# A change to a kernel

A Trainium2 kernel in raw Bass. Each change is traced through the code before it is run; then its result is given, and at the end why.

## The inputs

The reference program's inputs, by name, type and shape:

~~~text
L0_attn_x: float32 [4, 1024, 128]
L0_attn_wq: float32 [128, 128]
L0_attn_wk: float32 [128, 128]
L0_attn_wv: float32 [128, 128]
L0_attn_wo_w: float32 [128, 128]
L0_attn_wo_b: float32 [128]
L0_ffn_gate_w: float32 [128, 8]
L0_ffn_gate_b: float32 [8]
L0_ffn_w1: float32 [8, 128, 512]
L0_ffn_b1: float32 [8, 512]
L0_ffn_w2: float32 [8, 512, 128]
L0_ffn_b2: float32 [8, 128]
L1_attn_Wq: float32 [128, 128]
L1_attn_Wk: float32 [128, 128]
L1_attn_Wv: float32 [128, 128]
L1_attn_Wo: float32 [128, 128]
L1_ffn_w_gate: float32 [352, 128]
L1_ffn_w_up: float32 [352, 128]
L1_ffn_w_down: float32 [128, 352]
~~~

## The kernel

This version passes the check below. Parts that the changes do not touch are left out, as marked.

~~~python
import math
from contextlib import ExitStack
import concourse.bass as bass
from concourse import mybir
P = 128
HALF = 512
TH = HALF // P
DK = 8
G = 4
NG = 4
T = 8
NH = 2
E, FC = 8, 4
BLK = 16
STEPS = [[(0, g, qh, kt) for g in range(NG) for qh in range(NH) for kt in range(T)],
         [(1, g, qh, kt) for g in range(NG) for qh in range(NH) for kt in range(TH * (qh + 1))]]
QUADS = [[(layer, g, qt, kh) for g in range(NG) for qt in range(T)
          for kh in range(NH if layer == 0 else 1 + qt // TH)] for layer in range(2)]
QPG = [len(q) // NG for q in QUADS]
UNITS = [(e, th, fc) for e in range(E) for th in range(NH) for fc in range(FC)]
EARLY = QPG[0] + 6
class Plan:
    def __init__(self, a, b, ahead, quad_slots, lead=0, gap=0, unit_slots=0, ahead_at=0, free_at=0):
        self.a, self.b, self.ahead = a, b, ahead
        self.slots = []
        steps = [None] * lead + (STEPS[0] if a else []) + (STEPS[1] if b else []) + [None] * gap
        for i, s in enumerate(steps):
            self.slot(i)["step"] = s
        quads = ((QUADS[0][EARLY:] if a else []) + (QUADS[1] if b else [])
                 + (QUADS[0][:EARLY] if ahead else []))
        assert len(quads) == len(quad_slots)
        if a:
            for u in range(len(UNITS)):
                i = u * unit_slots // len(UNITS)
                self.slot(i)["m1"].append(("unit", u))
                self.slot(i + 1)["y"] = u
        for q, i in zip(quads, quad_slots):
            self.slot(i)["quad"] = q
            layer, g, qt, kh = q
            if qt == T - 1 and kh == NH - 1:
                self.slot(i)["combine"] = (layer, g)
                self.put(i + 1, ("mtr", layer, g))
        n = None
        for i, s in enumerate(steps):
            if s is None:
                continue
            layer, g, qh, kt = s
            self.slot(i + 1)["pv"] = s
            if kt == (T if layer == 0 else TH * (qh + 1)) - 1:
                self.slot(i + 1)["out"] = (layer, g, qh)
                at = self.put(i + 2, ("fin", layer, g, qh))
                if g == NG - 1 and qh == NH - 1:
                    at = max(self.put(at + 1, ("of", layer, i_)) for i_ in range(NH))
                    for i_ in range(NH):
                        self.put(at + 1, ("fp", layer, i_))
        if b:
            self.prepare(1, 0, 0)
        if ahead:
            self.prepare(0, ahead_at, free_at)
        self.number()
    def slot(self, i):
        while len(self.slots) <= i:
            self.slots.append(dict(step=None, pv=None, out=None, quad=None, combine=None, y=None,
                                   m1=[], m2=[], dve=[], sp=[]))
        return self.slots[i]
    def put(self, i, event):
        while True:
            s = self.slot(i)
            if event[0] in ("fin", "mtr") or len(s["m1"]) + len(s["m2"]) < 2:
                s["m2"].append(event)
                return i
            i += 1
    def prepare(self, layer, at, free):
        self.slot(at)["dve"].append(("stat", layer))
        self.slot(at + 1)["dve"].append(("norm", layer))
        i = at + 1
        for h in range(NH):
            i = self.put(i + 1, ("xT", layer, h))
        first = i
        for q in range(2):
            for h in range(NH):
                for part in (("a", "b") if layer == 0 else ("",)):
                    i = self.put(i + 1 if part != "b" else i, ("pj", layer, q, h, part))
                self.slot(i + 1)["dve"].append(("parts", layer, q, h))
            self.slot(i + 2)["sp"].append(("store", layer, q))
        self.slot(max(i + 3, free))["sp"].append(("load", layer))
        if layer == 0:
            i = self.put(i + 1, ("lg",))
            for k in range(3):
                self.slot(i + 1 + k)["dve"].append(("gates", k))
            i2 = max(i + 3, free + 5)
            for h in range(NH):
                i2 = self.put(i2 + 1, ("cT", h))
        i = max(i, free)
        for h in range(NH):
            i = self.put(i + 1, ("v", layer, h))
        if layer == 1:
            for h in range(NH):
                j = first + 2 + 3 * h
                self.slot(j)["dve"].append(("xq1", h))
                self.slot(j + 1)["dve"].append(("xq2", h))
                i = self.put(max(i, j + 1) + 1, ("xqT", h))
            for t in range(T):
                i = self.put(i + 1, ("gu", t, 0))
                i = self.put(i + 1, ("gu", t, 1))
                self.slot(i)["dve"].append(("q1", t))
                self.slot(i + 1)["dve"].append(("q2", t))
                i = self.put(i + 2, ("turn", t))
                j = self.put(i + 1, ("down", t))
                i = max(i, j) if len(self.slots) < 100 else i + 1
    def number(self):
        self.misc, self.steps, self.quads, self.outs, self.fins, self.mtrs = {}, {}, {}, {}, {}, {}
        self.combines, self.parts, self.masks, self.at = {}, {}, {}, {}
        for i, s in enumerate(self.slots):
            for e in s["m1"] + s["m2"] + s["dve"] + s["sp"]:
                self.at[e] = i
            for e in s["m1"] + s["m2"]:
                self.misc[e] = len(self.misc)
                if e[0] == "fin":
                    self.fins[e[1:]] = len(self.fins)
                if e[0] == "mtr":
                    self.mtrs[e[1:]] = len(self.mtrs)
            for d, key in ((self.steps, "step"), (self.quads, "quad"), (self.outs, "out"), (self.combines, "combine")):
                if s[key] is not None:
                    d[s[key]] = len(d)
            if s["step"] is not None and s["step"][0] == 1 and s["step"][3] // TH == s["step"][2]:
                self.masks[s["step"]] = len(self.masks)
            for e in s["dve"]:
                if e[0] == "parts":
                    self.parts[e[1:]] = len(self.parts)
MAIN = list(range(len(QUADS[0]) - EARLY + len(QUADS[1])))
PRE = Plan(False, False, True, quad_slots=list(range(22, 22 + EARLY)))
FIRST = Plan(True, False, True, quad_slots=MAIN[:len(QUADS[0]) - EARLY] + list(range(74, 74 + EARLY)), gap=34,
             unit_slots=90, ahead_at=48, free_at=66)
MID = Plan(True, True, True, quad_slots=MAIN + list(range(90, 90 + EARLY)), unit_slots=106, ahead_at=66, free_at=68)
NEAR = Plan(True, True, False, quad_slots=MAIN, unit_slots=106)
LAST = Plan(False, True, False, quad_slots=list(range(13, 13 + 48)), lead=28)
def two_layer_block(nc, x, wqa0, wqb0, wka0, wkb0, wv0, wo0, gate_w, gate_b, w1, b1, w2, b2wo,
                    wq1, wk1, wv1, wo1, wg, wu, wd, rope_c, rope_s, ident_d, diag_d, expert_d, out,
                    scratch):
    f32, bf16, u32 = mybir.dt.float32, mybir.dt.bfloat16, mybir.dt.uint32
    f32, bf16, u32 = mybir.dt.float32, mybir.dt.bfloat16, mybir.dt.uint32
    ALU, ACT, X = mybir.AluOpType, mybir.ActivationFunctionType, mybir.AxisListType.X
    B, S, D = x.shape
    H = NG * G
    F = w1.shape[2]
    F1 = wg.shape[0]
    FH = F1 // 2
    FC1 = -(-F1 // P)
    FL = F1 - (FC1 - 1) * P
    SCALE = 1.0 / math.sqrt(DK)
    EPS = 1e-5
    VW = 16
    OW = 32
    MROW = 6 * DK
    ROWS = MROW + 2
    NEG = -1e30
    ctx = ExitStack()
    with ctx:
        def sb(name, shape, dt=f32):
            return ctx.enter_context(nc.sbuf_tensor(name, shape, dt))
        def ps(name, width):
            return ctx.enter_context(nc.psum_tensor(name, [P, width], f32))
        batch_sems = []
        def sem(name, body=True):
            s = ctx.enter_context(nc.semaphore(name))
            if body:
                batch_sems.append(s)
            return s
        names = ["wqa0", "wqb0", "wka0", "wkb0", "wv0", "wo0", "wq1", "wk1", "wv1", "wo1"]
        W = {n: sb("s_" + n, [P, D]) for n in names}
# ... lines 172 to 179 left out
        expert = sb("expert", [P, E])
# ... lines 181 to 186 left out
        x_in = sb("x_in", [P, T, D])
        x_a = sb("x_a", [P, T, D])
        x_b = sb("x_b", [P, T, D])
        xn = sb("xn", [P, T, D])
        xnT = sb("xnT", [P, S])
        xnT_a = sb("xnT_a", [P, S])
        stats = sb("stats", [P, T, 6])
        mv = sb("mv", [P, T, 2])
        var = sb("var", [P, T])
        rstd = sb("rstd", [P, T])
# ... lines 197 to 199 left out
        QX = [sb(f"QX{i}", [P, H // 2, S], bf16) for i in range(2)]
        KX = [sb(f"KX{i}", [P, H // 2, S], bf16) for i in range(2)]
        VX = [sb(f"VX{i}", [P, T, H * VW]) for i in range(2)]
        PR = sb("PR", [P, 2, G * HALF])
# ... lines 204 to 212 left out
        logit = sb("logit", [P, T, E])
        top = sb("top", [P, T, 8])
        topi = sb("topi", [P, T, 8], u32)
        topf = sb("topf", [P, T, 2])
        dv = sb("dv", [P, T])
        ev = sb("ev", [P, T])
        ev1 = sb("ev1", [P, T])
        p1 = sb("p1", [P, T])
        p2 = sb("p2", [P, T])
        hit1 = sb("hit1", [P, T, E])
        hit2 = sb("hit2", [P, T, E])
        cw = sb("cw", [P, T, E])
        cw_n = sb("cw_n", [P, T, E + 1])
        cT = sb("cT", [E + 1, S])
        th = sb("th", [P, FH])
        hs = sb("hs", [P, F1])
        yq = sb("yq", [P, HALF])
        bq = sb("bq", [P, HALF])
        hq = sb("hq", [P, F1])
        NB = (2 * FC1 * D + F1) // BLK
        am = sb("am", [P, NB])
        sc = sb("sc", [P, NB])
        ri = sb("ri", [P, NB])
        xqT = sb("xqT", [P, S])
# ... lines 237 to 245 left out
        s_wq = sem("s_wq", False)
# ... lines 247 to 249 left out
        s_x = sem("s_x")
# ... lines 251 to 254 left out
        s_var = sem("s_var")
        s_rstd = sem("s_rstd")
        s_xn = sem("s_xn")
# ... lines 258 to 264 left out
        s_dv = sem("s_dv")
        s_ev = sem("s_ev")
        s_cw = sem("s_cw")
# ... lines 268 to 276 left out
        s_mb = sem("s_mb")
# ... lines 278 to 281 left out
        s_hq = sem("s_hq")
        s_xq = sem("s_xq")
        s_dve = sem("s_dve")
        def operand(t, h, lo, hi, rows):
            r = 64 * (h % 2)
            return t[r:r + rows, h // 2, lo:hi]
# ... lines 288 to 291 left out
        PARTS = ((0, 0, 1, 1, 0, 2), (0, 1, 0, 1, 2, 0))
        o_up, o_dn, o_end = FC1 * D, 2 * FC1 * D, 2 * FC1 * D + F1
        PRf = PR[:, :, :].rearrange("p a n -> p (a n)")
        raw, raw_y, raw_b = PRf[:, 0:o_end], PRf[:, o_end:2 * o_end], PRf[:, 2 * o_end:3 * o_end]
# ... lines 296 to 304 left out
        def expert_load(e):
            return ((w1r[:, e % 2, :], w1[e]), (w2r[:, e % 2, :, :], w2[e].rearrange("(c p) d -> p c d", p=P)))
        loads += [*expert_load(0), *expert_load(1)]
        LOADED = 16 * len(loads)
        def copy(dst, src):
            return nc.scalar.activation(dst, src, ACT.Copy)
        def mm(dst, lhsT, rhs, start=True, stop=True, **kw):
            return nc.tensor.matmul(dst, lhsT, rhs, start=start, stop=stop, **kw)
        def turn(dst, src):
            return nc.tensor.transpose(dst, src, ident[0:src.shape[0], 0:src.shape[0]])
        v = nc.vector
        links, dve_sem = [0], [s_dve0]
        def link(ins):
            links[0] += 1
            ins.then_inc(dve_sem[0], 1)
            nc.vector.wait_ge(dve_sem[0], links[0])
        def fp4_head(src, y, bb, n):
            nb = n // BLK
            blocks = lambda t: t.rearrange("p (n k) -> p n k", k=BLK)
            wide = lambda t: t[:, 0:nb].rearrange("p (n o) -> p n o", o=1).to_broadcast([P, nb, BLK])
            link(v.tensor_reduce(am[:, 0:nb], blocks(src), axis=X, op=ALU.max, apply_absolute_value=True))
            link(v.tensor_scalar(sc[:, 0:nb], am[:, 0:nb], 1.0 / 6.0, 1e-12, ALU.mult, ALU.max))
            link(v.reciprocal(ri[:, 0:nb], sc[:, 0:nb]))
            link(v.scalar_tensor_tensor(blocks(y), blocks(src), 1.0 - 2.0 ** -22, wide(ri), ALU.mult, ALU.mult))
            link(v.tensor_scalar(bb.bitcast(u32), y.bitcast(u32), 0x7FFFFFFF, None, ALU.bitwise_and))
            link(v.tensor_scalar(bb, bb, 1.0, None, ALU.max))
        def fp4_tail(y, bb, dd, n):
            nb = n // BLK
            K = 2.0 ** 22 + 1.0
            M = 1.5 * 2.0 ** 22
            blocks = lambda t: t.rearrange("p (n k) -> p n k", k=BLK)
            wide = lambda t: t[:, 0:nb].rearrange("p (n o) -> p n o", o=1).to_broadcast([P, nb, BLK])
            link(v.scalar_tensor_tensor(dd, bb, K, bb, ALU.mult, ALU.subtract))
            link(v.scalar_tensor_tensor(bb, bb, K, dd, ALU.mult, ALU.subtract))
            link(v.tensor_scalar(y, y, -1.0, 1.0, ALU.max, ALU.min))
            link(v.tensor_scalar(y, y, M, M, ALU.add, ALU.subtract))
            link(v.tensor_tensor(y, y, bb, ALU.mult))
            return v.tensor_tensor(blocks(dd), blocks(y), wide(sc), ALU.mult)
        with nc.Block() as block:
            @block.sync
            def _(sp):
                sp.wait_ge(s_clr, 1)
                for dst, src in loads:
                    sp.dma_start(dst, src).then_inc(s_w, 16)
            @block.gpsimd
            def _(pool):
                nc.gpsimd.memset(raw, 0.0).then_inc(s_clr, 1)
                nc.gpsimd.memset(minus_half[:, :], -0.5).then_inc(s_pre, 1)
                nc.gpsimd.memset(cw_n[:, :, :], 1.0).then_inc(s_pre, 1)
                for i in range(2):
                    nc.gpsimd.memset(VX[i][:, :, :], 0.0).then_inc(s_pre, 1)
                    nc.gpsimd.memset(KX[i][:, :, :], 1.0).then_inc(s_pre, 1)
                nc.gpsimd.memset(mparts[1][:, :, :], NEG).then_inc(s_pre, 1)
                pool.wait_ge(s_pre, 7)
                for i in range(2):
                    ones = VX[i][:, :, :].rearrange("p t (h w) -> p (t h) w", w=VW)[:, :, DK:DK + 1]
                    nc.gpsimd.memset(ones, 1.0).then_inc(s_pre, 1)
            @block.scalar
            def _(act):
                act.wait_ge(s_wt, 1)
                copy(wgT[:, :], pE[:, 0:F1]).then_inc(s_we, 1)
                act.wait_ge(s_wt, 2)
                copy(wuT[:, :], pM[:, 0:F1]).then_inc(s_we, 1)
                act.wait_ge(s_wt, 3)
                copy(wdT[:, 0:FC1 - 1, :], pO[:, 0:(FC1 - 1) * P]).then_inc(s_we, 1)
                copy(wdT[0:FL, FC1 - 1, :], pO[0:FL, (FC1 - 1) * P:FC1 * P]).then_inc(s_we, 1)
                act.wait_ge(s_w, LOADED)
                act.wait_ge(s_pre, 9)
            @block.tensor
            def _(pe):
                pe.wait_ge(s_w, LOADED)
                pe.wait_ge(s_wq, 1)
                for o, dst in ((0, pE), (o_up, pM)):
                    for c in range(FC1):
                        n = min(P, F1 - P * c)
                        last = turn(dst[:, P * c:P * c + n], raw[0:n, o + D * c:o + D * c + D])
                    last.then_inc(s_wt, 1)
                for c in range(FC1):
                    n = min(P, F1 - P * c)
                    last = turn(pO[0:n, P * c:P * c + P], raw[:, o_dn + P * c:o_dn + P * c + n])
                last.then_inc(s_wt, 1)
                pe.wait_ge(s_we, 4)
                pe.wait_ge(s_pre, 9)
            @block.vector
            def _(dve):
                dve.wait_ge(s_w, LOADED)
                fp4_head(raw, raw_y, raw_b, o_end)
                fp4_tail(raw_y, raw_b, raw, o_end).then_inc(s_wq, 1)
                dve.wait_ge(s_we, 4)
                link(v.memset(pO[:, :], 0.0))
                dve.wait_ge(s_pre, 9)
        def body(plan, x_next, out_prev):
            misc, fills = plan.misc, len(plan.misc)
            n_a = len(STEPS[0]) if plan.a else 0
# ... lines 399 to 401 left out
            for k, key in enumerate(plan.mtrs):
                group[key] = k
            def filled(e):
                return misc[e] + 1
            def read(e):
                return misc[e] + 1
            def events(s):
                return [(misc[e], e) for e in s["m2"]]
            with nc.Block() as block:
                @block.sync
                def _(sp):
                    if plan.ahead:
                        if plan.a:
                            sp.wait_ge(s_xc, 1)
                        sp.dma_start(x_in[:, :, :], x_next).then_inc(s_x, 16)
                    for s in plan.slots:
                        for e in s["sp"]:
                            layer = e[1]
                            if e[0] == "store":
                                q = e[2]
                                sp.wait_ge(s_hi, plan.parts[layer, q, NH - 1] + 1)
                                sp.wait_ge(s_mid, plan.parts[layer, q, NH - 1] + 1)
                                sp.wait_ge(s_lo, plan.parts[layer, q, NH - 1] + 1)
                                sp.dma_start(scratch[layer, q].rearrange("a f n -> f a n"),
                                             parts[:, q, :, :]).then_inc(s_scr, 16)
# ... lines 427 to 510 left out
                def _(act):
# ... lines 512 to 528 left out
                    for i, s in enumerate(plan.slots):
# ... lines 530 to 558 left out
                        for k, e in events(s):
# ... lines 560 to 562 left out
                            if e[0] == "pj" and e[1] == 1:
                                _, layer, q, h, _ = e
                                act.wait_ge(s_mb, k + 1)
                                copy(parts[:, q, 0, HALF * h:HALF * h + HALF], pX[:, :]).then_inc(s_hi, 1)
                            if e[0] == "v":
                                act.wait_ge(s_mb, k + 1)
                                _, layer, h = e
                                if layer == 0 and plan.a:
# ... lines 571 to 573 left out
                            if e[0] == "cT":
                                act.wait_ge(s_mb, k + 1)
                                copy(cT[:, HALF * e[1]:HALF * e[1] + HALF], pX[0:E + 1, :]).then_inc(s_mf, 1)
                            if e[0] == "xqT":
                                act.wait_ge(s_mb, k + 1)
                                copy(xqT[:, HALF * e[1]:HALF * e[1] + HALF], pX[:, :]).then_inc(s_mf, 1)
                            if e[0] == "gu":
                                act.wait_ge(s_mb, k + 1)
                                nc.scalar.activation(th[:, :], pX[:, 0:FH], ACT.Tanh, scale=0.5).then_inc(s_th, 1)
                            if e[0] == "turn":
                                act.wait_ge(s_mb, k + 1)
                                copy(hqT[:, 0:FC1 - 1, :], pX[:, 0:(FC1 - 1) * P])
                                copy(hqT[0:FL, FC1 - 1, :], pX[0:FL, (FC1 - 1) * P:FC1 * P]).then_inc(s_mf, 1)
                            if e[0] == "of":
                                act.wait_ge(s_mb, k + 1)
                                copy(ofT[:, HALF * e[2]:HALF * e[2] + HALF], pX[:, :]).then_inc(s_mf, 1)
                        for e in s["dve"]:
                            if e[0] == "parts" and e[1] == 0:
                                _, layer, q, h = e
                                n = plan.parts[layer, q, h]
                                act.wait_ge(s_rem, n + 1 - (2 * NH if plan.b else 0))
                                copy(parts[:, q, 1, HALF * h:HALF * h + HALF], rb[:, n % 2, :]).then_inc(s_mid, 1)
                            if e == ("gates", 1):
                                act.wait_ge(s_dv, 1)
                                nc.scalar.activation(ev[:, :], dv[:, :], ACT.Exp).then_inc(s_ev, 1)
                @block.tensor
                def _(pe):
                    def score(s, j):
                        layer, g, qh, kt = s["step"]
                        n = plan.steps[s["step"]]
                        off = 0 if layer == 0 else max(0, P * (kt - TH * qh))
                        h, k = G * g + j, 4 * n + j
                        if k >= 3:
                            pe.wait_ge(s_ex, k - 2)
                        bank = HALF * (k % 3)
                        mm(pE[:, bank + off:bank + HALF], operand(KX[layer], h, P * kt, P * kt + P, ROWS),
                           operand(QX[layer], h, HALF * qh + off, HALF * qh + HALF, ROWS)).then_inc(s_sc, 1)
                    def quad_pair(s, pair):
# ... lines 612 to 615 left out
                        if pair == 0 and s["quad"] == QUADS[layer][0]:
                            pe.wait_ge(s_op, 384 * loaded[layer])
                        for j in (2 * pair, 2 * pair + 1):
                            k = 4 * i + j
# ... lines 620 to 626 left out
                    def project(w, h):
                        return mm(pX[:, :], w[:, :], xnT[:, HALF * h:HALF * h + HALF])
                    normed = 0
                    for s in plan.slots:
# ... lines 631 to 679 left out
                        for k, e in events(s):
# ... lines 681 to 731 left out
                            if e[0] == "fp":
                                _, layer, i = e
                                for t in range(TH):
# ... lines 735 to 737 left out
                                    if layer == 0:
                                        last = mm(pX[:, P * t:P * t + P], cT[:, P * tt:P * tt + P], b2s[:, :],
                                                  start=False)
                            last.then_inc(s_mb, 1)
                @block.vector
                def _(dve):
# ... lines 744 to 746 left out
                    if plan.a:
                        v.tensor_copy(cw[:, :, :], cw_n[:, :, 0:E])
                        link(v.tensor_copy(x_a[:, :, :], x_in[:, :, :]))
                        dve.sem_inc(s_xc, 1)
                    def maxima(s, js):
                        if s["quad"] is None:
                            return
                        layer, g, qt, kh = s["quad"]
                        for j in js:
                            k = 4 * plan.quads[s["quad"]] + j
                            w = HALF if layer == 0 else min(HALF, P * (qt + 1) - HALF * kh)
                            dst = mparts[layer][:, T * j + qt, kh:kh + 1]
                            bank = HALF * (k % 2)
                            dve.wait_ge(s_mx, k + 1)
                            if k >= 2:
                                dve.wait_ge(s_mr, k - 1)
                            if layer == 0 or P * (qt + 1) > HALF * (kh + 1):
                                v.tensor_reduce(dst, pM[:, bank:bank + w], axis=X, op=ALU.max).then_inc(s_mr, 1)
                            else:
                                v.tensor_tensor_reduce(out=junk[k % 2][:, 0:w], in0=pM[:, bank:bank + w],
                                                       in1=diag[:, HALF - w:HALF], scale=1.0, scalar=NEG,
                                                       op0=ALU.add, op1=ALU.max, accum_out=dst).then_inc(s_mr, 1)
                    def flat(t, i):
                        return t[:, TH * i:TH * i + TH, :].rearrange("p t d -> p (t d)")
                    normed = 0
                    for s in plan.slots:
                        maxima(s, (0, 1))
                        maxima(s, (2, 3))
                        if s["combine"] is not None:
                            dve.wait_ge(s_mr, 4 * (plan.quads[s["quad"]] + 1))
                            v.tensor_reduce(mneg[:, :], mparts[s["combine"][0]][:, :, :], axis=X, op=ALU.max,
                                            negate=True).then_inc(s_ng, 1)
                            dve.wait_ge(s_ng, plan.combines[s["combine"]] + 1)
                        if s["y"] is not None and s["y"] % FC == FC - 1:
# ... lines 781 to 783 left out
                            for t in range(TH):
                                tt = TH * half + t
                                ins = v.scalar_tensor_tensor(x_a[:, tt, :], pY[:, P * t:P * t + P], cw[:, tt, ex:ex + 1],
                                                             x_a[:, tt, :], ALU.mult, ALU.add)
                            ins.then_inc(s_yf, 1)
                            dve.wait_ge(s_yf, u // FC + 1)
                        for k, e in events(s):
                            if e[0] == "pj":
                                _, layer, q, h, part = e
                                n = plan.parts[layer, q, h]
                                half = slice(HALF * h, HALF * h + HALF)
                                dve.wait_ge(s_mb, k + 1)
                                if n >= 2:
                                    dve.wait_ge(s_lo, n - 1)
                                if part == "a":
                                    v.tensor_tensor(ra[:, n % 2, :], pX[:, :], rc[:, half], ALU.mult).then_inc(s_mf, 1)
                                elif part == "b":
                                    v.tensor_tensor(rb[:, n % 2, :], pX[:, :], rs[:, half], ALU.mult).then_inc(s_mf, 1)
                                else:
                                    dve.wait_ge(s_hi, n + 1)
                                    v.tensor_tensor(rb[:, n % 2, :], pX[:, :], parts[:, q, 0, half],
                                                    ALU.subtract).then_inc(s_mf, 1)
                            if e[0] == "lg":
                                dve.wait_ge(s_mb, k + 1)
                                v.tensor_tensor(logit[:, :, :], pX[:, 0:T * E].rearrange("p (t e) -> p t e", e=E),
                                                gb[:, :].rearrange("p (o e) -> p o e", o=1).to_broadcast([P, T, E]),
                                                ALU.add).then_inc(s_mf, 1)
                                dve.wait_ge(s_mf, k + 1)
                            if e[0] == "mtr":
                                dve.wait_ge(s_mb, k + 1)
                                if group[e[1:]]:
                                    dve.wait_ge(s_row, 128 * group[e[1:]])
                                link(v.tensor_copy(mT[:, 0, :], pX[0:G * T, 0:P]))
                                v.tensor_tensor(mT[:, 1, :], pX[0:G * T, 0:P], mT[:, 0, :], ALU.subtract).then_inc(s_mf, 1)
                            if e[0] == "fin":
                                _, layer, g, qh = e
                                dve.wait_ge(s_mb, k + 1)
                                o4 = pX[:, :].rearrange("p (q j w) -> p q j w", j=G, w=OW)
                                link(v.reciprocal(linv[:, :, :], o4[:, :, :, DK]))
                                dst = otok[:, TH * qh:TH * qh + TH, G * DK * g:G * DK * g + G * DK]
                                inv = linv[:, :, :].rearrange("p q (j o) -> p q j o", o=1).to_broadcast([P, TH, G, DK])
                                v.tensor_tensor(dst.rearrange("p q (j w) -> p q j w", w=DK), o4[:, :, :, 0:DK], inv,
                                                ALU.mult).then_inc(s_mf, 1)
                            if e[0] == "gu":
                                t, half = e[1:]
                                dve.wait_ge(s_th, NH * t + half + 1)
                                h_ = hs[:, FH * half:FH * half + FH]
                                link(v.scalar_tensor_tensor(h_, th[:, :], 1.0, pX[:, 0:FH], ALU.add, ALU.mult))
                                v.scalar_tensor_tensor(h_, h_, 0.5, pX[:, FH:2 * FH], ALU.mult, ALU.mult).then_inc(s_mf, 1)
                                dve.wait_ge(s_mf, k + 1)
                            if e[0] == "down":
                                dve.wait_ge(s_mb, k + 1)
                                v.tensor_tensor(x_b[:, e[1], :], x_b[:, e[1], :], pX[:, 0:D], ALU.add).then_inc(s_mf, 1)
                                dve.wait_ge(s_mf, k + 1)
                            if e[0] == "fp":
                                _, layer, i = e
                                dst = flat((x_a, x_b)[layer], i)
                                dve.wait_ge(s_mb, k + 1)
                                v.tensor_tensor(dst, dst, pX[:, :], ALU.add).then_inc(s_mf, 1)
                                dve.wait_ge(s_mf, k + 1)
                        for e in s["dve"]:
                            if e[0] == "stat":
                                src = (x_in, x_b)[e[1]]
                                if e[1] == 0:
                                    dve.wait_ge(s_x, 16)
                                for t in range(T):
                                    link(v.bn_stats(stats[:, t, :], src[:, t, :]))
                                    link(v.bn_aggr(mv[:, t, :], stats[:, t, :]))
                                v.tensor_scalar(var[:, :], mv[:, :, 1], EPS, None, ALU.add).then_inc(s_var, 1)
                            if e[0] == "norm":
                                src = (x_in, x_b)[e[1]]
                                normed += 1
                                dve.wait_ge(s_rstd, normed)
                                if e[1] == 0 and plan.b:
                                    dve.wait_ge(s_mb, filled(("xqT", NH - 1)))
                                for t in range(T):
                                    v.tensor_scalar(xn[:, t, :], src[:, t, :], mv[:, t, 0:1], rstd[:, t:t + 1],
                                                    ALU.subtract, ALU.mult).then_inc(s_xn, 1)
                            if e == ("gates", 0):
                                for t in range(T // 2):
                                    link(v.max(top[:, t, :], logit[:, t, :]))
                                    link(v.max_index(topi[:, t, :], top[:, t, :], logit[:, t, :]))
                            if e == ("gates", 1):
                                for t in range(T // 2, T):
                                    link(v.max(top[:, t, :], logit[:, t, :]))
                                    link(v.max_index(topi[:, t, :], top[:, t, :], logit[:, t, :]))
                                link(v.tensor_copy(topf[:, :, :], topi[:, :, 0:2]))
                                v.tensor_tensor(dv[:, :], top[:, :, 1], top[:, :, 0], ALU.subtract).then_inc(s_dv, 1)
                            if e == ("gates", 2):
                                dve.wait_ge(s_ev, 1)
                                link(v.tensor_scalar(ev1[:, :], ev[:, :], 1.0, None, ALU.add))
                                link(v.reciprocal(p1[:, :], ev1[:, :]))
                                link(v.tensor_tensor(p2[:, :], p1[:, :], ev[:, :], ALU.mult))
                                ids = expert[:, :].rearrange("p (o e) -> p o e", o=1).to_broadcast([P, T, E])
                                for i, (hit, p) in enumerate(((hit1, p1), (hit2, p2))):
                                    link(v.tensor_tensor(hit[:, :, :], ids, topf[:, :, i:i + 1].to_broadcast([P, T, E]),
                                                         ALU.is_equal))
                                    link(v.tensor_tensor(hit[:, :, :], hit[:, :, :],
                                                         p[:, :].rearrange("p (t o) -> p t o", o=1).to_broadcast([P, T, E]),
                                                         ALU.mult))
                                v.tensor_tensor(cw_n[:, :, 0:E], hit1[:, :, :], hit2[:, :, :], ALU.add).then_inc(s_cw, 1)
                            if e[0] == "xq1":
                                fp4_head(flat(xn, e[1]), yq[:, :], bq[:, :], HALF)
                            if e[0] == "xq2":
                                dve.wait_ge(s_mb, filled(("xT", 1, e[1])))
                                fp4_tail(yq[:, :], bq[:, :], flat(xn, e[1]), HALF).then_inc(s_xq, 1)
                            if e[0] == "q1":
                                fp4_head(hs[:, :], yq[:, 0:F1], bq[:, 0:F1], F1)
                            if e[0] == "q2":
                                if e[1]:
                                    dve.wait_ge(s_mb, filled(("turn", e[1] - 1)))
                                fp4_tail(yq[:, 0:F1], bq[:, 0:F1], hq[:, :], F1).then_inc(s_hq, 1)
            nc.all_engine_barrier(sems_to_clear=range(batch_sems[0].num, batch_sems[-1].num + 1))
        def tokens(view, b):
            return view[bass.ds(b, 1)].rearrange("o p t d -> (o p) t d")
        body(PRE, x_v[0], None)
        body(FIRST, x_v[1], None)
        with nc.Fori(0, B - 2) as b:
# ... lines 902 to 904 left out
def kernel(**inputs):
# ... lines 906 to 909 left out
    D, S, E = 128, 1024, 8
# ... lines 911 to 939 left out
    for name, v in arrays.items():
        v = arrays[name] = np.ascontiguousarray(v)
        args.append(nc.dram_tensor("in_" + name, v.shape, mybir.dt.from_np(v.dtype), kind="ExternalInput").ap())
    out = nc.dram_tensor("out_0", a["L0_attn_x"].shape, mybir.dt.float32, kind="ExternalOutput").ap()
    scratch = nc.dram_tensor("scratch", (2, 2, 3, D, S), mybir.dt.bfloat16, kind="Internal").ap()
# ... lines 945 to 948 left out
~~~

## The check

Each version is built for the chip and then run in the instruction-level simulator with its race detector on. The run must end, and the outputs must be finite and agree with the reference within bounds. A version can fail by a data race, a semaphore race, a deadlock, NaN or inf, wrong values, a read of memory that it has not written, or a refusal by the build. The simulator fills memory that was never written with NaN and refuses most reads of bytes that still belong to an earlier tile. The race detector takes semaphore waits and drains, with what follows from them, as order. Queue order serves between TensorE's matmuls and transposes, except in the row-tile case below; on another engine it does not order a compute instruction's write after an earlier compute instruction's read, whatever the distance. It also counts as data races, when nothing orders them, two engines on one PSUM bank and 32-partition quadrant, reads included; two matmuls from different row tiles of one tiling mode into one bank and quadrant; and two Pool instructions in which different Q7 cores both read or both write the same 16 partitions, the cores being counted from each operand's start partition. A wait on an engine's compute instruction covers its earlier compute instructions. Most reads of SBUF or PSUM bytes last written under another tensor's name are refused, padding included.

## Change 1, to the kernel above

~~~diff
--- before.py
+++ after.py
@@ -12,6 +12,7 @@
 NH = 2
 E, FC = 8, 4
 BLK = 16
+FP4_STEPS = 12
 STEPS = [[(0, g, qh, kt) for g in range(NG) for qh in range(NH) for kt in range(T)],
          [(1, g, qh, kt) for g in range(NG) for qh in range(NH) for kt in range(TH * (qh + 1))]]
 QUADS = [[(layer, g, qt, kh) for g in range(NG) for qt in range(T)
@@ -20,8 +21,9 @@
 UNITS = [(e, th, fc) for e in range(E) for th in range(NH) for fc in range(FC)]
 EARLY = QPG[0] + 6
 class Plan:
-    def __init__(self, a, b, ahead, quad_slots, lead=0, gap=0, unit_slots=0, ahead_at=0, free_at=0):
-        self.a, self.b, self.ahead = a, b, ahead
+    def __init__(self, a, b, ahead, quad_slots, lead=0, gap=0, unit_slots=0, ahead_at=0, free_at=0,
+                 ease=0):
+        self.a, self.b, self.ahead, self.ease, self.place = a, b, ahead, ease, 0
         self.slots = []
         steps = [None] * lead + (STEPS[0] if a else []) + (STEPS[1] if b else []) + [None] * gap
         for i, s in enumerate(steps):
@@ -61,7 +63,7 @@
     def slot(self, i):
         while len(self.slots) <= i:
             self.slots.append(dict(step=None, pv=None, out=None, quad=None, combine=None, y=None,
-                                   m1=[], m2=[], dve=[], sp=[]))
+                                   m1=[], m2=[], dve=[], sp=[], small=[[] for _ in range(4)]))
         return self.slots[i]
     def put(self, i, event):
         while True:
@@ -70,10 +72,19 @@
                 s["m2"].append(event)
                 return i
             i += 1
+    def chain(self, i, steps):
+        self.place = max(self.place, 4 * i)
+        at = []
+        for e in steps:
+            self.slot(self.place // 4)["small"][self.place % 4].append(e)
+            at.append(self.place // 4)
+            self.place += 1
+        return at
     def prepare(self, layer, at, free):
-        self.slot(at)["dve"].append(("stat", layer))
-        self.slot(at + 1)["dve"].append(("norm", layer))
-        i = at + 1
+        i = self.chain(at, [("stats", layer, t) for t in range(0, T, 2)] + [("means", layer, t) for t in range(0, T, TH)]
+                       + [("var", layer)])[-1]
+        self.slot(i)["dve"].append(("stat", layer))
+        i = self.chain(i + 1, [("norm", layer, t) for t in range(0, T, 2)])[-1]
         for h in range(NH):
             i = self.put(i + 1, ("xT", layer, h))
         first = i
@@ -86,9 +97,11 @@
         self.slot(max(i + 3, free))["sp"].append(("load", layer))
         if layer == 0:
             i = self.put(i + 1, ("lg",))
-            for k in range(3):
-                self.slot(i + 1 + k)["dve"].append(("gates", k))
-            i2 = max(i + 3, free + 5)
+            at = self.chain(i + 1, [("best", t) for t in range(0, T, 2)] + [("which", t) for t in range(0, T, 2)]
+                            + [("diff",)])[-1]
+            self.slot(at)["dve"].append(("gates",))
+            at = self.chain(at + 1, [("soft", 0), ("soft", 1), ("soft", 2), ("hits",), ("weigh",), ("cw",)])[-1]
+            i2 = max(at, free + 4)
             for h in range(NH):
                 i2 = self.put(i2 + 1, ("cT", h))
         i = max(i, free)
@@ -96,18 +109,15 @@
             i = self.put(i + 1, ("v", layer, h))
         if layer == 1:
             for h in range(NH):
-                j = first + 2 + 3 * h
-                self.slot(j)["dve"].append(("xq1", h))
-                self.slot(j + 1)["dve"].append(("xq2", h))
-                i = self.put(max(i, j + 1) + 1, ("xqT", h))
+                j = self.chain(first, [("xq", h, k) for k in range(FP4_STEPS)])[-1]
+                i = self.put(max(i, j) + 1, ("xqT", h))
             for t in range(T):
                 i = self.put(i + 1, ("gu", t, 0))
                 i = self.put(i + 1, ("gu", t, 1))
-                self.slot(i)["dve"].append(("q1", t))
-                self.slot(i + 1)["dve"].append(("q2", t))
-                i = self.put(i + 2, ("turn", t))
-                j = self.put(i + 1, ("down", t))
-                i = max(i, j) if len(self.slots) < 100 else i + 1
+                at = self.chain(i + 1, [("hq", t, k) for k in range(FP4_STEPS)])
+                j = self.put(at[-1] + 1, ("turn", t))
+                j = self.put(j + 1, ("down", t))
+                i = max(i, at[3]) + self.ease
     def number(self):
         self.misc, self.steps, self.quads, self.outs, self.fins, self.mtrs = {}, {}, {}, {}, {}, {}
         self.combines, self.parts, self.masks, self.at = {}, {}, {}, {}
@@ -318,27 +328,34 @@
             links[0] += 1
             ins.then_inc(dve_sem[0], 1)
             nc.vector.wait_ge(dve_sem[0], links[0])
-        def fp4_head(src, y, bb, n):
-            nb = n // BLK
-            blocks = lambda t: t.rearrange("p (n k) -> p n k", k=BLK)
-            wide = lambda t: t[:, 0:nb].rearrange("p (n o) -> p n o", o=1).to_broadcast([P, nb, BLK])
-            link(v.tensor_reduce(am[:, 0:nb], blocks(src), axis=X, op=ALU.max, apply_absolute_value=True))
-            link(v.tensor_scalar(sc[:, 0:nb], am[:, 0:nb], 1.0 / 6.0, 1e-12, ALU.mult, ALU.max))
-            link(v.reciprocal(ri[:, 0:nb], sc[:, 0:nb]))
-            link(v.scalar_tensor_tensor(blocks(y), blocks(src), 1.0 - 2.0 ** -22, wide(ri), ALU.mult, ALU.mult))
-            link(v.tensor_scalar(bb.bitcast(u32), y.bitcast(u32), 0x7FFFFFFF, None, ALU.bitwise_and))
-            link(v.tensor_scalar(bb, bb, 1.0, None, ALU.max))
-        def fp4_tail(y, bb, dd, n):
+        def fp4_step(k, src, y, bb, dd, n):
             nb = n // BLK
             K = 2.0 ** 22 + 1.0
             M = 1.5 * 2.0 ** 22
             blocks = lambda t: t.rearrange("p (n k) -> p n k", k=BLK)
             wide = lambda t: t[:, 0:nb].rearrange("p (n o) -> p n o", o=1).to_broadcast([P, nb, BLK])
-            link(v.scalar_tensor_tensor(dd, bb, K, bb, ALU.mult, ALU.subtract))
-            link(v.scalar_tensor_tensor(bb, bb, K, dd, ALU.mult, ALU.subtract))
-            link(v.tensor_scalar(y, y, -1.0, 1.0, ALU.max, ALU.min))
-            link(v.tensor_scalar(y, y, M, M, ALU.add, ALU.subtract))
-            link(v.tensor_tensor(y, y, bb, ALU.mult))
+            if k == 0:
+                return v.tensor_reduce(am[:, 0:nb], blocks(src), axis=X, op=ALU.max, apply_absolute_value=True)
+            if k == 1:
+                return v.tensor_scalar(sc[:, 0:nb], am[:, 0:nb], 1.0 / 6.0, 1e-12, ALU.mult, ALU.max)
+            if k == 2:
+                return v.reciprocal(ri[:, 0:nb], sc[:, 0:nb])
+            if k == 3:
+                return v.scalar_tensor_tensor(blocks(y), blocks(src), 1.0 - 2.0 ** -22, wide(ri), ALU.mult, ALU.mult)
+            if k == 4:
+                return v.tensor_scalar(bb.bitcast(u32), y.bitcast(u32), 0x7FFFFFFF, None, ALU.bitwise_and)
+            if k == 5:
+                return v.tensor_scalar(bb, bb, 1.0, None, ALU.max)
+            if k == 6:
+                return v.scalar_tensor_tensor(dd, bb, K, bb, ALU.mult, ALU.subtract)
+            if k == 7:
+                return v.scalar_tensor_tensor(bb, bb, K, dd, ALU.mult, ALU.subtract)
+            if k == 8:
+                return v.tensor_scalar(y, y, -1.0, 1.0, ALU.max, ALU.min)
+            if k == 9:
+                return v.tensor_scalar(y, y, M, M, ALU.add, ALU.subtract)
+            if k == 10:
+                return v.tensor_tensor(y, y, bb, ALU.mult)
             return v.tensor_tensor(blocks(dd), blocks(y), wide(sc), ALU.mult)
         with nc.Block() as block:
             @block.sync
@@ -388,8 +405,9 @@
             @block.vector
             def _(dve):
                 dve.wait_ge(s_w, LOADED)
-                fp4_head(raw, raw_y, raw_b, o_end)
-                fp4_tail(raw_y, raw_b, raw, o_end).then_inc(s_wq, 1)
+                for k in range(FP4_STEPS - 1):
+                    link(fp4_step(k, raw, raw_y, raw_b, raw, o_end))
+                fp4_step(FP4_STEPS - 1, raw, raw_y, raw_b, raw, o_end).then_inc(s_wq, 1)
                 dve.wait_ge(s_we, 4)
                 link(v.memset(pO[:, :], 0.0))
                 dve.wait_ge(s_pre, 9)
@@ -593,7 +611,7 @@
                                 n = plan.parts[layer, q, h]
                                 act.wait_ge(s_rem, n + 1 - (2 * NH if plan.b else 0))
                                 copy(parts[:, q, 1, HALF * h:HALF * h + HALF], rb[:, n % 2, :]).then_inc(s_mid, 1)
-                            if e == ("gates", 1):
+                            if e[0] == "gates":
                                 act.wait_ge(s_dv, 1)
                                 nc.scalar.activation(ev[:, :], dv[:, :], ACT.Exp).then_inc(s_ev, 1)
                 @block.tensor
@@ -768,10 +786,100 @@
                                                        op0=ALU.add, op1=ALU.max, accum_out=dst).then_inc(s_mr, 1)
                     def flat(t, i):
                         return t[:, TH * i:TH * i + TH, :].rearrange("p t d -> p (t d)")
-                    normed = 0
+                    def own():
+                        if links[0]:
+                            dve.wait_ge(s_dve, links[0])
+                    def count(ins):
+                        links[0] += 1
+                        ins.then_inc(s_dve, 1)
+                    def small_step(e):
+                        kind = e[0]
+                        if kind in ("stats", "means", "norm"):
+                            src, t0 = (x_in, x_b)[e[1]], e[2]
+                        if kind == "stats":
+                            if e[1] == 0 and t0 == 0:
+                                dve.wait_ge(s_x, 16)
+                            for t in (t0, t0 + 1):
+                                count(v.bn_stats(stats[:, t, :], src[:, t, :]))
+                        if kind == "means":
+                            own()
+                            for t in range(t0, t0 + TH):
+                                count(v.bn_aggr(mv[:, t, :], stats[:, t, :]))
+                        if kind == "var":
+                            own()
+                            v.tensor_scalar(var[:, :], mv[:, :, 1], EPS, None, ALU.add).then_inc(s_var, 1)
+                        if kind == "norm":
+                            dve.wait_ge(s_rstd, loaded[e[1]])
+                            if e[1] == 0 and t0 == 0 and plan.b:
+                                dve.wait_ge(s_mb, filled(("xqT", NH - 1)))
+                            for t in (t0, t0 + 1):
+                                v.tensor_scalar(xn[:, t, :], src[:, t, :], mv[:, t, 0:1], rstd[:, t:t + 1],
+                                                ALU.subtract, ALU.mult).then_inc(s_xn, 1)
+                        if kind == "best":
+                            for t in (e[1], e[1] + 1):
+                                count(v.max(top[:, t, :], logit[:, t, :]))
+                        if kind == "which":
+                            own()
+                            for t in (e[1], e[1] + 1):
+                                count(v.max_index(topi[:, t, :], top[:, t, :], logit[:, t, :]))
+                        if kind == "diff":
+                            own()
+                            v.tensor_tensor(dv[:, :], top[:, :, 1], top[:, :, 0], ALU.subtract).then_inc(s_dv, 1)
+                            count(v.tensor_copy(topf[:, :, :], topi[:, :, 0:2]))
+                        if kind == "soft":
+                            own()
+                            if e[1] == 0:
+                                dve.wait_ge(s_ev, 1)
+                                count(v.tensor_scalar(ev1[:, :], ev[:, :], 1.0, None, ALU.add))
+                            if e[1] == 1:
+                                count(v.reciprocal(p1[:, :], ev1[:, :]))
+                            if e[1] == 2:
+                                count(v.tensor_tensor(p2[:, :], p1[:, :], ev[:, :], ALU.mult))
+                        if kind == "hits":
+                            own()
+                            ids = expert[:, :].rearrange("p (o e) -> p o e", o=1).to_broadcast([P, T, E])
+                            for i, hit in enumerate((hit1, hit2)):
+                                count(v.tensor_tensor(hit[:, :, :], ids, topf[:, :, i:i + 1].to_broadcast([P, T, E]),
+                                                      ALU.is_equal))
+                        if kind == "weigh":
+                            own()
+                            for hit, p in ((hit1, p1), (hit2, p2)):
+                                count(v.tensor_tensor(hit[:, :, :], hit[:, :, :],
+                                                      p[:, :].rearrange("p (t o) -> p t o", o=1).to_broadcast([P, T, E]),
+                                                      ALU.mult))
+                        if kind == "cw":
+                            own()
+                            v.tensor_tensor(cw_n[:, :, 0:E], hit1[:, :, :], hit2[:, :, :], ALU.add).then_inc(s_cw, 1)
+                        if kind == "xq":
+                            _, h, k = e
+                            own()
+                            if k == 0:
+                                dve.wait_ge(s_xn, T)
+                            if k == FP4_STEPS // 2:
+                                dve.wait_ge(s_mb, filled(("xT", 1, h)))
+                            ins = fp4_step(k, flat(xn, h), yq[:, :], bq[:, :], flat(xn, h), HALF)
+                            if k == FP4_STEPS - 1:
+                                ins.then_inc(s_xq, 1)
+                            else:
+                                count(ins)
+                        if kind == "hq":
+                            _, t, k = e
+                            own()
+                            if k == FP4_STEPS // 2 and t:
+                                dve.wait_ge(s_mb, filled(("turn", t - 1)))
+                            ins = fp4_step(k, hs[:, :], yq[:, 0:F1], bq[:, 0:F1], hq[:, :], F1)
+                            if k == FP4_STEPS - 1:
+                                ins.then_inc(s_hq, 1)
+                            else:
+                                count(ins)
                     for s in plan.slots:
                         maxima(s, (0, 1))
-                        maxima(s, (2, 3))
+                        for e in s["small"][0] + s["small"][1]:
+                            small_step(e)
+                        maxima(s, (2,))
+                        for e in s["small"][2]:
+                            small_step(e)
+                        maxima(s, (3,))
                         if s["combine"] is not None:
                             dve.wait_ge(s_mr, 4 * (plan.quads[s["quad"]] + 1))
                             v.tensor_reduce(mneg[:, :], mparts[s["combine"][0]][:, :, :], axis=X, op=ALU.max,
@@ -841,58 +949,8 @@
                                 dve.wait_ge(s_mb, k + 1)
                                 v.tensor_tensor(dst, dst, pX[:, :], ALU.add).then_inc(s_mf, 1)
                                 dve.wait_ge(s_mf, k + 1)
-                        for e in s["dve"]:
-                            if e[0] == "stat":
-                                src = (x_in, x_b)[e[1]]
-                                if e[1] == 0:
-                                    dve.wait_ge(s_x, 16)
-                                for t in range(T):
-                                    link(v.bn_stats(stats[:, t, :], src[:, t, :]))
-                                    link(v.bn_aggr(mv[:, t, :], stats[:, t, :]))
-                                v.tensor_scalar(var[:, :], mv[:, :, 1], EPS, None, ALU.add).then_inc(s_var, 1)
-                            if e[0] == "norm":
-                                src = (x_in, x_b)[e[1]]
-                                normed += 1
-                                dve.wait_ge(s_rstd, normed)
-                                if e[1] == 0 and plan.b:
-                                    dve.wait_ge(s_mb, filled(("xqT", NH - 1)))
-                                for t in range(T):
-                                    v.tensor_scalar(xn[:, t, :], src[:, t, :], mv[:, t, 0:1], rstd[:, t:t + 1],
-                                                    ALU.subtract, ALU.mult).then_inc(s_xn, 1)
-                            if e == ("gates", 0):
-                                for t in range(T // 2):
-                                    link(v.max(top[:, t, :], logit[:, t, :]))
-                                    link(v.max_index(topi[:, t, :], top[:, t, :], logit[:, t, :]))
-                            if e == ("gates", 1):
-                                for t in range(T // 2, T):
-                                    link(v.max(top[:, t, :], logit[:, t, :]))
-                                    link(v.max_index(topi[:, t, :], top[:, t, :], logit[:, t, :]))
-                                link(v.tensor_copy(topf[:, :, :], topi[:, :, 0:2]))
-                                v.tensor_tensor(dv[:, :], top[:, :, 1], top[:, :, 0], ALU.subtract).then_inc(s_dv, 1)
-                            if e == ("gates", 2):
-                                dve.wait_ge(s_ev, 1)
-                                link(v.tensor_scalar(ev1[:, :], ev[:, :], 1.0, None, ALU.add))
-                                link(v.reciprocal(p1[:, :], ev1[:, :]))
-                                link(v.tensor_tensor(p2[:, :], p1[:, :], ev[:, :], ALU.mult))
-                                ids = expert[:, :].rearrange("p (o e) -> p o e", o=1).to_broadcast([P, T, E])
-                                for i, (hit, p) in enumerate(((hit1, p1), (hit2, p2))):
-                                    link(v.tensor_tensor(hit[:, :, :], ids, topf[:, :, i:i + 1].to_broadcast([P, T, E]),
-                                                         ALU.is_equal))
-                                    link(v.tensor_tensor(hit[:, :, :], hit[:, :, :],
-                                                         p[:, :].rearrange("p (t o) -> p t o", o=1).to_broadcast([P, T, E]),
-                                                         ALU.mult))
-                                v.tensor_tensor(cw_n[:, :, 0:E], hit1[:, :, :], hit2[:, :, :], ALU.add).then_inc(s_cw, 1)
-                            if e[0] == "xq1":
-                                fp4_head(flat(xn, e[1]), yq[:, :], bq[:, :], HALF)
-                            if e[0] == "xq2":
-                                dve.wait_ge(s_mb, filled(("xT", 1, e[1])))
-                                fp4_tail(yq[:, :], bq[:, :], flat(xn, e[1]), HALF).then_inc(s_xq, 1)
-                            if e[0] == "q1":
-                                fp4_head(hs[:, :], yq[:, 0:F1], bq[:, 0:F1], F1)
-                            if e[0] == "q2":
-                                if e[1]:
-                                    dve.wait_ge(s_mb, filled(("turn", e[1] - 1)))
-                                fp4_tail(yq[:, 0:F1], bq[:, 0:F1], hq[:, :], F1).then_inc(s_hq, 1)
+                        for e in s["small"][3]:
+                            small_step(e)
             nc.all_engine_barrier(sems_to_clear=range(batch_sems[0].num, batch_sems[-1].num + 1))
         def tokens(view, b):
             return view[bass.ds(b, 1)].rearrange("o p t d -> (o p) t d")
~~~

### Trace

1. Hunks in order.
- `FP4_STEPS = 12` is new.
- `Plan.__init__` gains `ease` (0 in every plan, since the `Plan(...)` lines are untouched) and `place`.
- `slot` gains four `small` lists; `chain` lays Vector steps four to a slot.
- `prepare`: stat, norm, gates, xq and hq become chains. Only ("stat", layer) and ("gates",) stay in `dve`. `cT` goes from `free + 5` to `free + 4`, and hq pacing changes.
- `fp4_head`/`fp4_tail` become `fp4_step`; the prologue loops over it.
- ScalarE matches `e[0] == "gates"`.
- VectorE gets `own`, `count` and `small_step`. Maxima 2 and 3 are split, and the old `dve` loop goes. Buffers touched include stats, mv, var, xn, top, topi, topf, dv, hit1/hit2, cw_n, am, sc, ri, yq, bq, hs, hq. Semaphores include s_dve, s_xn, s_mb, s_rstd, s_hq, s_xq.

2. Prologue. Old head (6) and tail (6) gave 11 links and one s_wq increment. The new loop links k = 0..10, then step 11 increments s_wq. Operands match: src and dd are both `raw`, and dd is first written at step 6, after step 3 last reads src. Identical work.

3. Does `count` without an immediate wait leave a read-after-write open? In "stats", t0 = 0, 2, 4, 6 each write two separate rows. "means" calls `own()` before `bn_aggr`, and "var" calls `own()` before reading mv. The norm step waits on s_rstd, which follows s_var, which follows that `own()`. The skill on the Vector engine says its drain does not make a same-engine read-after-write safe, so these waits matter; each consumer has one. In the gate chain, "which", "diff", "soft", "hits", "weigh" and "cw" all open with `own()`. topf is counted in "diff" before "hits" waits.

4. Removed waits. `normed` becomes `loaded[e[1]]`. Its definition is left out, but `384 * loaded[layer]` counts the load in which a layer comes within the body. Layer 1 is prepared first where both exist, giving 1 then 2; with layer 0 alone it is 1. That is the old count, if the left-out definition agrees. The s_x wait stays at t0 = 0, and so does the xqT wait guarding xn.

5. Uncounted final steps: step 11 of xq increments s_xq, not s_dve, and reads yq and sc. Can the next chain overwrite sc early? Next k = 0 writes only am, whose reader (k = 1) `own()` covers. Next k = 1 waits for that counted k = 0, and a wait on an engine's compute instruction covers its earlier compute instructions, step 11 included. Then k = 1 may write sc and k = 3 yq. Likewise for hq.

6. xq at layer 1. Stats fill slots 0–1 (seven steps), norm slot 2, xT slots 3 and 4, so `first` = 4. For h = 0 the chain takes slots 4–6, for h = 1 slots 7–9. k = 0 waits s_xn ≥ 8, all eight layer-1 norms. k = 6 overwrites xn after `filled(("xT", 1, h))`, in slots 3 and 4, against steps in slots 5 and 8. No cycle.

7. hq in MID is the main deadlock question: k = 6 of tile t waits for turn t-1 to be filled, so that turn must lie in an earlier slot. Units occupy floor(106u/64): 0, 1, 3, 4, 6, 8, 9, 11, 13, 14, 16, 18, 19, 21 and so on. Fins are forced at 9, 17, 25, 33, 41, 49 and mtr at 10, 26, 42. Placing by hand:
- v go to 10 and 11, xqT to 12 and 13.
- t = 0: gu 14, 15; chain 16–18; turn 19; down 20.
- t = 1: gu 17, 18; chain 19–21, k = 6 in 20 after turn 19; turn 22; down 23.
- t = 2: gu 20, 21; chain 22–24, k = 6 in 23 after turn 22; turn 25; down 27.
- t = 3: gu 24, 27; chain 28–30; turn 31; down 32.
- t = 4: gu 29, 30; chain 31–33, k = 6 in 32 after 31; turn 34; down 35.
- t = 5: gu 32, 35; chain 36–38; turn 39; down 40.
- t = 6: gu 37, 38; chain 39–41, k = 6 in 40 after 39; turn 42; down 43.
- t = 7: gu 40, 44; chain 45–47; turn 48; down 50.
Every turn precedes the waiting slot. NEAR has the same layer-1 placement.

8. LAST has no units. From i, gu take i+1 and i+2, the chain i+3 to i+5, turn i+6, and the next k = 6 falls in i+7. Slot i+6 otherwise holds at most a forced fin or mtr, so the turn fits.

9. Does the faster pacing let gu overwrite hs before step 3 has read it? Next gu lies at `at[3] + 1` or later (t = 0: step 3 in 16, gu in 17). Chains start on slot boundaries, so step 4 is `small[0]` of slot 17, before events. Its `own()` waits for step 3's count: the write-after-read is ordered. Conversely k = 0 starts after the gu slot, and gu ends in `dve.wait_ge(s_mf, k + 1)`.

10. hqT: turn t must follow down t-1. Pairs (down, turn): 20/22, 23/25, 27/31, 32/34, 35/39, 40/42, 43/48. In order, and PE numbers events in slot order.

11. Layer 0 ahead in MID. `place` is 192 after hq, below 4·66, so stats occupy 66–67 and norm 68. xT land at 70 and 71, the projections run from 72 to 80, load is at 83 and the quads at 90. lg is at 82, best 83, which 84, diff 85, soft and hits 86, cw 87, cT after that. In FIRST, load is `max(i + 3, 66)` and the quads start at 74. No load slips past its quads.

12. cT one slot earlier: FIRST allows 71, MID 88 in fact. The layer-0 fp events reading cT follow fin 65 and of near 66–67, so they sit near 67–69 and get lower misc numbers. ScalarE's cT copy waits s_mb for a later PE event, so old reads are done.

13. ScalarE gates: at its slot's end it waits s_dv, from diff in that same slot before VectorE's events. soft 0 starts a slot later, so ScalarE is past that wait's producer. The rstd producer is left out; it keeps a "stat" marker, now at the var slot, and var is issued before that slot's end. cw_n is rewritten late, after cw was copied at body start.

14. Maxima split: order 0, 1, 2, 3 is kept, with s_mx and s_mr waits per k. Small steps between them wait on earlier slots or on VectorE's own earlier steps. Counts mixed with `link` on s_dve are all VectorE increments with one running total; the body's reset of `links` is left out.

15. Weighing. No printed line gives a race, cycle or changed value. The riskiest access is gu's write of hs against step 3; it is closed by `own()` ahead of step 4. The remaining doubt is left-out code that might look up the dropped "norm" or numbered "gates" markers, or define `loaded` otherwise. The forecast is a pass.

Verdict before the run: it passes the check (chance of passing: 83 in 100).

### Result

The version passed the check.

## Why change 1 passed

A near version failed with a data race:

~~~text
RaceCondition: Single-core race (core 0)
READ(xn) without proper synchronization with prior op WRITE(xn) which is DVE instruction #3300, but this READ is only synchronized with DVE instructions through #3299.
Prior Instruction I-20684 : DVE TensorScalarPtr wait:S[s_rstd]>=1 out=[dt.float32@xn_set:[[1024, 128], [1, 128]]] in=[dt.float32@x_b_set:[[1024, 128], [1, 128]], dt.float32@mv_set:[[16, 128], [1, 1]], dt.float32@rstd_set:[[8, 128], [1, 1]]] op0=AluOpType.subtract reverse0=False op1=AluOpType.mult reverse1=False apply_transpose=False is_tensor_scalar_addr=False is_scalar_tensor_tensor=False is_tensor_tensor_scan=False negate_second_output=False  update:S[s_xn]++1
[cut]
~~~

From that version to this one:

~~~diff
--- before.py
+++ after.py
@@ -854,4 +854,6 @@
                             _, h, k = e
                             own()
+                            if k == 0:
+                                dve.wait_ge(s_xn, T)
                             if k == FP4_STEPS // 2:
                                 dve.wait_ge(s_mb, filled(("xT", 1, h)))
~~~

The most fragile access is the first `xq` step, `tensor_reduce` over `flat(xn, h)`. The `norm` steps that write xn increment only s_xn, while `own()` waits on s_dve, and at h = 0, k = 0 no step counted on s_dve has come after them, so there `own()` does not reach them. `dve.wait_ge(s_xn, T)` at k = 0 does: in MID, NEAR and LAST layer 1 is normalised first, so 8 means all eight layer-1 norms, for both halves.

The near version differs only by lacking that wait. Its message names a norm as the write: `TensorScalarPtr` from x_b, mv and rstd into xn, updating s_xn. It is DVE #3300; the read reaches only #3299, likely the `var` instruction, through s_rstd. The reader is cut off; likely it is `xq` k = 0.

The old kernel had `xq1` at `first + 2`, after VectorE had met a `pj` wait on s_mb. TensorE issues that projection after the xT transposes, whose own wait on s_xn is likely but left out. The new chain begins in slot `first`, its k = 0 runs before that slot's events, and the first `pj` comes a slot later, so that cover is gone.

The message shows the missing order, and the rule is in the Trainium skill's Vector engine page: the automatic drain after every Vector op does not make a same-engine read after write safe.

On a chip. No chip run of this version is shown, and a pass in the simulator leaves that open.

The trace in hindsight. The forecast was right. Step 6 decided it: "k = 0 waits s_xn ≥ 8, all eight layer-1 norms" names the very line whose absence failed, though it does not say that `own()` misses the norms. Step 12 is right in its slots for FIRST but a slot low for MID: "of near 66–67, so they sit near 67–69". In MID slot 66 already holds a unit and an mtr, so of falls in 67 and 68 and fp in 69 and 70. Its conclusion stands, since cT starts at 88. Step 8 is not exact: in LAST slot 25 holds an mtr and the down of tile 2, so from i = 24 the gu of tile 4 fall in 26 and 27 and its turn in 31; each turn still precedes the slot that waits for it. Step 1's "Only" leaves out `parts`, which also stays in `dve`. Steps 4, 13 and 14 rested on left-out lines: `loaded`, the rstd producer, the reset of `links`. The pass settles in the simulator that these agree with the change.

To carry over. When same-engine steps move earlier and a shared completion counter replaces waits after each instruction, check for every read that its writer, or a later compute instruction of that engine ahead of the wait, increments that counter; a writer covered in neither way needs another wait that covers it or an explicit drain.
